# A change to a kernel

A Trainium2 kernel in raw Bass. Each change is traced through the code before it is run; then its result is given, and at the end why.

## The kernel

This version passes the check below. Parts that the changes do not touch are left out, as marked.

~~~python
from contextlib import ExitStack
from math import exp
import concourse.bass as bass
from concourse import mybir
import numpy as np
F32 = mybir.dt.float32
BF16 = mybir.dt.bfloat16
I32 = mybir.dt.int32
U8 = mybir.dt.uint8
ALU = mybir.AluOpType
ACT = mybir.ActivationFunctionType
AX_X = mybir.AxisListType.X
P = 128
B, S, D = 8, 512, 256
TB = S // P
NT = B * TB
KD = D // P
SC = 64
NH, HD = 16, 16
HH = NH // KD
NP = HH // 2
G = 4
GR = P // G
VW = HD + 1
LN_EPS = 1e-5
# ... lines 26 to 32 stand in the diff
def shape_constants():
    p = np.arange(P)
    f = np.float32
    out = {"ident": np.eye(P, dtype=f)}
    row = p % GR
    half = np.arange(2)
    for name, scale in (("of_head8", 64 ** -0.5), ("of_head4", 0.25)):
        out[name] = ((row[:, None] // HD) == half[None, :]).astype(f) * f(scale)
    out["minus_max"] = np.concatenate([-(row[:, None] == (2 * k + p // SC)[None, :]).astype(f) for k in range(KD)], 1)
    out["sums"] = ((p // SC)[:, None] == (np.arange(GR) // HD)[None, :]).astype(f)
    swap = np.zeros((P, P), f)
# ... lines 44 to 46 left out
    inv = (f(1.0) / np.power(f(10000.0), np.arange(0, HD, 2, dtype=f) / f(HD))).astype(f)
    for name, n in (("q", S), ("k", SC)):
        pos = (f(10.0) * (np.arange(n, dtype=f) / f(n))).astype(f)
        ang = (inv[(p % HD) // 2][:, None] * pos[None, :]).astype(f)
        out["cos_" + name] = np.cos(ang).astype(f)
        out["sin_" + name] = np.sin(ang).astype(f)
    q = np.arange(P)
    tok = np.arange(TB)[None, :, None] * P + p[:, None, None]
    out["earlier"] = (np.arange(S)[None, None, :] < tok).astype(f).reshape(P, TB * S)
    out["expert"] = np.broadcast_to(np.arange(8, dtype=f)[None, :], (P, 8)).copy()
    out["before"] = (q[:, None] < q[None, :]).astype(f)
    out["ones"] = np.ones((P, P), f)
    out["batch_slot"] = np.broadcast_to((q[:NT] // TB * 256).astype(f)[None, :], (P, NT)).copy()
    out["token"] = (np.arange(TB)[None, :] * P + p[:, None]).astype(f)
    out["region"] = np.broadcast_to((np.arange(NE) * (B * S + P)).astype(f)[None, :], (P, NE)).copy()
    out["slot_start"] = np.broadcast_to(P * np.arange(MOE_TILES, dtype=f)[None, :], (P, MOE_TILES)).copy()
# ... lines 63 to 66 left out
    at, cols = 0, {}
# ... lines 68 to 85 left out
        self.tensor, self.at, self.end = tensor, first, end
# ... lines 87 to 116 left out
def flamingo_kernel(nc, T, out, stages):
    ctx = ExitStack()
    with ctx:
# ... lines 120 to 124 left out
        def stage_sems(k):
# ... lines 126 to 128 left out
            handles[k % 2] = held = [nc.alloc_semaphore(name=f"held{k}_{num}", num=num) for num in numbers[k % 2]]
# ... lines 130 to 141 left out
        x_all = sb("x_all", [P, NT + TB, D])
# ... lines 143 to 155 left out
        PS = ctx.enter_context(nc.psum_tensor("PS", [P, 8, 512], F32))
        def const(name, rows=P):
            at, n = CONST_AT[name]
            return consts[0:rows, at:at + n]
        ident = const("ident")
# ... lines 161 to 170 left out
        spare = sem("spare")
# ... lines 172 to 176 left out
        for k, name in enumerate(stages):
# ... lines 178 to 182 left out
            half = STAGES.index(name) % 2
            s.w = Carver(mem, half * W_N, (half + 1) * W_N)
# ... lines 185 to 194 left out
            s.gate = tg[:, STAGES.index(name) // 2 + 4 * (STAGES.index(name) % 2):][:, 0:1]
            stage, s.own_sem = stage_sems(k), sem
            s.var_ready, s.rstd_ready, s.ln_ready, s.xnT_psum, s.xnT_ready = (
                stage(f"{name}_{n}") for n in ("var_ready", "rstd_ready", "ln_ready", "xnT_psum", "xnT_ready"))
# ... lines 199 to 204 left out
        def dve_layernorm(dve, order, s, i, last_read=None):
            for t in range(TB):
                order.mark(dve.bn_stats(stats[:, t, :], x_all[:, i * TB + t, :]))
            order.settle()
            dve.sem_inc(spare, 1)
# ... lines 210 to 217 left out
            for t in range(TB):
                dve.tensor_scalar(xn[:, t, :], x_all[:, i * TB + t, :], mean_var[:, t, 0:1], rstd[:, t:t + 1],
# ... lines 220 to 222 left out
        def ln_variance(dve, order, s):
            order.settle()
            dve.sem_inc(spare, 1)
# ... lines 226 to 236 left out
        def stage_start(eng, s):
# ... lines 238 to 241 left out
            if s.k >= 2:
                eng.wait_ge(sems_cleared, s.k - 1)
                eng.sem_inc(spare, 1)
# ... lines 245 to 264 left out
        env.LN_MARKS, env.PS, env.act_copy_xnT, env.const = LN_MARKS, PS, act_copy_xnT, const
        env.ctx2T, env.dve_layernorm, env.ident, env.mean_var = ctx2T, dve_layernorm, ident, mean_var
        env.minus_half, env.nc, env.ones_bf = minus_half, nc, ones_bf
        env.pe_transpose_xn, env.pool_rstd, env.rstd, env.spare = pe_transpose_xn, pool_rstd, rstd, spare
        env.stage_start, env.stats, env.var_eps, env.x_all = stage_start, stats, var_eps, x_all
# ... lines 270 to 272 left out
        def load_x(sp, b):
            sp.dma_start(x_all[:, b * TB:(b + 1) * TB, :], T["x"][b].rearrange("(t p) d -> p t d", p=P)).then_inc(x_loaded[min(b, 2)], 16)
# ... lines 275 to 280 left out
        def _(sp):
            for k, s in enumerate(plans):
# ... lines 283 to 303 left out
                if s.name == "L1_ffn":
                    for entered, at in ((s.sems["up_psum"], 1), (s.xnT_ready, 1), (s.var_ready, 2), (s.rstd_ready, 1)):
# ... lines 306 to 315 left out
        def _(pool):
# ... lines 317 to 324 left out
        def _(act):
# ... lines 326 to 342 left out
        def _(dve):
# ... lines 344 to 347 left out
            dve.sem_inc(zeros_ready, 1)
# ... lines 349 to 355 left out
        def _(pe):
# ... lines 357 to 366 left out
def plan_xattn(s, T, sem, small):
# ... lines 368 to 374 left out
    def weight(w, c):
# ... lines 376 to 406 left out
        s.a.at = s.previous.back_end
# ... lines 408 to 418 left out
    s.sems = {n: sem(f"{s.name}_{n}") for n in (
# ... lines 420 to 430 left out
def wait_for(eng, sem, value):
    if not (isinstance(value, int) and value <= 0):
        eng.wait_ge(sem, value)
# ... lines 434 to 443 left out
    turn(B, 0, ahead=False, drain=True)
# ... lines 445 to 449 left out
def xattn_pe(pe, e, s):
    PS, nc = e.PS, e.nc
# ... lines 452 to 488 left out
    def scores(b, f):
# ... lines 490 to 495 left out
        if s.masked:
            for g in range(G):
                row = s.mask_row[g * GR:g * GR + 1, :].rearrange("a (o b s) -> a o b s", o=1, s=SC)[:, :, s.of_turn[b]:s.of_turn[b] + 1, :]
# ... lines 499 to 546 left out
    def project_out(b, t):
# ... lines 548 to 551 left out
        if t % 2 == 1:
            last.then_inc(s.sems["y_psum"], 1)
# ... lines 554 to 563 left out
    def logits(b):
        if b == 0:
            pe.wait_ge(m.small_loaded, 16 * 3)
# ... lines 567 to 579 left out
        nc.tensor.matmul(out, e.const("before"), m.picked[:, TB * NE:(2 * TB + 1) * NE], start=True, stop=False)
# ... lines 581 to 591 left out
        now, before, old, route, place = turn_of(s, n)
# ... lines 593 to 681 left out
def plan_units(s, T, sem, small):
# ... lines 683 to 685 left out
    u.rows = T["unit_rows"].rearrange("(b t p) d -> b p t d", p=P, t=TB)
    c = Carver(small, 0, MOE_N)
    u.sum, u.minus_mean, u.ssq, u.rstd, u.n2 = (c.take(NT) for _ in range(5))
    u.rnorm, u.scale, u.norm, u.shift, u.raw, u.dots = (c.take(NT) for _ in range(6))
# ... lines 690 to 692 left out
    u.sems = {n: sem(f"{s.name}_unit_{n}") for n in ("summed", "mean", "squared", "scaled", "ready", "product", "dot", "dots")}
    u.stored = [sem(f"{s.name}_unit_stored{h}") for h in range(2)]
    return u
def units_sync(sp, e, s):
    u = s.units
    for b in range(EARLY_UNITS):
        if b == 3:
            sp.wait_ge(s.xnT_psum, KD * B)
            sp.wait_ge(u.stored[0], 16)
            sp.dma_start(e.xn[:], u.rows[0]).then_inc(s.next.parts[0].sems["loaded"], 16)
        sp.wait_ge(u.sems["ready"], TB * (b + 1))
        sp.dma_start(u.rows[b], u.unit[:, b % 2, :, :]).then_inc(u.stored[b % 2], 16)
def unit_rows(act, e, u, b):
    act.wait_ge(u.sems["scaled"], b + 1)
    for t in range(TB):
        n = b * TB + t
        e.nc.scalar.activation(u.unit[:, b % 2, t, :], e.x_all[:, n, :], ACT.Identity, bias=u.shift[:, n:n + 1],
                             scale=u.scale[:, n:n + 1]).then_inc(u.sems["ready"], 1)
# ... lines 711 to 715 left out
def product(pool, e, u, b):
    pool.wait_ge(u.stored[b % 2], 16 * (b // 2 + 1))
    tiles = u.unit[:, b % 2, :, :]
    e.nc.gpsimd.tensor_tensor(tiles, tiles, u.token.rearrange("p (o d) -> p o d", o=1).broadcast_to([P, TB, D]), ALU.mult)\
        .then_inc(u.sems["product"], 1)
def dots(pool, e, u, b):
    c = slice(b * TB, (b + 1) * TB)
    pool.wait_ge(u.sems["dot"], TB * (b + 1))
    e.nc.gpsimd.tensor_tensor(u.dots[:, c], u.raw[:, c], u.norm[:, c], ALU.mult).then_inc(u.sems["dots"], 1)
def xattn_act(act, order, e, s):
    PS, nc = e.PS, e.nc
# ... lines 727 to 730 left out
    for f in range(KD):
        act.wait_ge(s.sems["k_psum"], f + 1)
        nc.scalar.activation(s.kT[:, f, :], PS[:, s.k_bank + f, :], ACT.Identity, bias=s.bk[:, f:f + 1]).then_inc(s.sems["k_ready"], 1)
# ... lines 734 to 737 left out
    def query(b, f):
# ... lines 739 to 742 left out
        nc.scalar.activation(s.raw[:, f, :] if s.rope else s.qT[:, b % 3, f, :], PS[:, BANK_M + f, :], ACT.Identity,
# ... lines 744 to 754 left out
    def copy_yT(b):
        if b == 0:
            act.wait_ge(m.small_loaded, 16 * 3)
        wait_for(act, m.sems["lr_psum"], b)
        for k in range(KD):
            act.wait_ge(m.sems["yT_psum"], KD * b + k + 1)
            nc.scalar.activation(yT[:, k, :], PS[:, routing_bank(b) + k, :], ACT.Identity, scale=m.rms_w[:, k:k + 1])\
# ... lines 762 to 770 left out
    def ratios(b):
        act.wait_ge(m.sems["diff_ready"], b + 1)
        wait_for(act, m.sems["meta_ready"], b - 1)
        nc.scalar.activation(m.ratio[:, b % 2, :], m.diff[:, b % 2, :], ACT.Exp).then_inc(m.sems["ratio_ready"], 1)
    def normalised(b):
        act.wait_ge(m.sems["norm_ready"], 3 * (b + 1))
        if b >= Y_BUFS:
            act.wait_ge(m.scattered_s[b % Y_BUFS], 16 * 2 * TB * (b // Y_BUFS))
        for t in range(TB):
            nc.scalar.activation(m.y_rows[b % Y_BUFS][:, t, 0:D], e.x_all[:, b * TB + t, :], ACT.Identity,
                                 bias=m.shift[:, b % 2, t:t + 1], scale=m.scale[:, b % 2, t:t + 1]).then_inc(m.sems["y_ready"], 1)
    def residual(b):
        for t in range(TB):
            tile = e.x_all[:, b * TB + t, :]
            nc.scalar.activation(tile, tile, ACT.Identity, bias=m.res_shift[:, b % 2, t:t + 1],
# ... lines 786 to 792 stand in the diff
        for t in range(TB):
            nc.scalar.activation(e.xn[:, t, :], e.x_all[:, b * TB + t, :], ACT.Identity,
                                 bias=m.xn_shift[:, b * TB + t:b * TB + t + 1], scale=s.rstd[:, b * TB + t:b * TB + t + 1]).then_inc(s.ln_ready, 1)
    u = s.units
    def unit_sums(b):
        act.wait_ge(e.x_updated, s.x_before + TB * (b + 1))
        wait_for(act, u.sems["dot"], TB * (b - 1))
        for t in range(TB):
            n = b * TB + t
            nc.scalar.activation(u.unit[:, b % 2, t, :], e.x_all[:, n, :], ACT.Copy, accum_out=u.sum[:, n:n + 1])\
                .then_inc(u.sems["summed"], 1)
    def unit_squares(b):
        act.wait_ge(u.sems["mean"], b + 1)
        for t in range(TB):
            n = b * TB + t
            nc.scalar.activation(u.unit[:, b % 2, t, :], e.x_all[:, n, :], ACT.Square, bias=u.minus_mean[:, n:n + 1],
# ... lines 809 to 828 left out
        now, before, old, route, place = turn_of(s, n)
# ... lines 830 to 877 left out
def xattn_dve(dve, order, e, s):
    PS = e.PS
    handed = s.handed if s.front else None
    def stats(b):
# ... lines 882 to 885 left out
        for t in range(TB):
            order.mark(dve.bn_stats(e.stats[:, t, :], e.x_all[:, s.of_turn[b] * TB + t, :]))
# ... lines 888 to 891 left out
        c = slice(b * TB, (b + 1) * TB)
        dve.tensor_scalar(s.var_eps[:, c], s.mean_var[:, c, 1], LN_EPS, None, ALU.add).then_inc(s.var_ready, 1)
    def apply(b):
        dve.wait_ge(s.rstd_ready, b + 1)
        wait_for(dve, s.xnT_psum, KD * b)
        for t in range(TB):
            n = b * TB + t
            dve.tensor_scalar(e.xn[:, t, :], e.x_all[:, s.of_turn[b] * TB + t, :], s.mean_var[:, n, 0:1], s.rstd[:, n:n + 1],
# ... lines 900 to 939 left out
    dve.sem_inc(s.sems["keys"], 1)
    def place_values(p):
# ... lines 942 to 946 left out
        for h in range(2):
            r = slice(h * SC, (h + 1) * SC)
# ... lines 949 to 972 left out
    def add_out(b):
        dve.wait_ge(s.sems["biased"], b + 1)
        for t in range(TB):
            dve.wait_ge(s.sems["y_psum"], 2 * b + t // 2 + 1)
            tile = e.x_all[:, s.of_turn[b] * TB + t, :]
            dve.scalar_tensor_tensor(tile, PS[:, BANK_M + 1 - t // 2, (t % 2) * D:(t % 2 + 1) * D], s.gate, tile, ALU.mult, ALU.add)\
# ... lines 979 to 1005 left out
    def shares(b):
        dve.wait_ge(m.sems["ratio_ready"], b + 1)
        wait_for(dve, m.sems["meta_ready"], b - 1)
# ... lines 1009 to 1011 left out
    def pick_experts(b):
# ... lines 1013 to 1019 left out
        wait_for(dve, m.sems["meta_ready"], b - 1)
# ... lines 1021 to 1068 left out
    dve.tensor_scalar(s.gbo, s.bo, s.gate, None, ALU.mult).then_inc(s.sems["setup"], 1)
# ... lines 1070 to 1074 left out
    for n in range(B + 1 if s.front else s.turns):
        now, before, old, route, place = turn_of(s, n)
# ... lines 1077 to 1107 left out
        if s.handed and not handed and n == 1:
            add_back(dve, e, s.handed, B - 1)
            dve.wait_ge(s.handed.sems["merged"], TB * B)
            dve.sem_inc(e.x_updated, NT)
# ... lines 1112 to 1142 left out
def xattn_pool(pool, order, e, s):
# ... lines 1144 to 1170 left out
    def add_bias(b):
        pool.wait_ge(s.ln_ready, TB * (b + 1))
        tiles = e.x_all[:, s.of_turn[b] * TB:(s.of_turn[b] + 1) * TB, :]
# ... lines 1174 to 1183 left out
    def row_ends(b):
# ... lines 1185 to 1192 left out
        pool.sem_inc(m.sems["meta_ready"], 1)
    def scatter(b, first, end):
        if b == 0 and first == 0:
            pool.wait_ge(m.filled, 16 * (NE + 1))
        pool.wait_ge(m.sems["slots"], b + 1)
        pool.wait_ge(m.sems["meta_ready"], b + 1)
# ... lines 1199 to 1207 left out
    def unit_scales(b):
# ... lines 1209 to 1218 left out
        nc.gpsimd.tensor_tensor(u.shift[:, c], u.minus_mean[:, c], u.scale[:, c], ALU.mult).then_inc(u.sems["scaled"], 1)
# ... lines 1220 to 1261 left out
        now, before, old, route, place = turn_of(s, n)
# ... lines 1263 to 1287 left out
OF_SLOT = (B - 1,) + tuple(range(B - 1))
def plan_ffn1(s, T, sem, small):
# ... lines 1290 to 1301 left out
    s.a.at = s.previous.recip_end
    s.xng, s.hT = take(TB, D), take(KD, S)
    s.a.at = s.previous.a.at
    s.hn, s.gb2, s.half_gate = take(TB, D), take(D), take(1)
    s.sems = {n: sem(f"{s.name}_{n}") for n in (
# ... lines 1307 to 1311 left out
def ffn1_pe(pe, e, s):
    PS, nc = e.PS, e.nc
    x = s.next
    def up(i, n):
# ... lines 1316 to 1320 left out
        last.then_inc(s.sems["up_psum"], 1)
    def down(i, t):
# ... lines 1323 to 1366 left out
def ffn1_act(act, order, e, s):
    PS, nc = e.PS, e.nc
    x = s.next
    act.wait_ge(s.weights_loaded, 16 * len(s.loads))
    def front(i):
        for k in range(KD):
            act.wait_ge(s.xnT_psum, KD * i + k + 1)
            nc.scalar.activation(s.hT[:, k, :], PS[:, k, :], ACT.Identity, bias=s.beta[:, k:k + 1],
                                 scale=s.gamma[:, k:k + 1]).then_inc(s.xnT_ready, 1)
    def silu(i, n):
        act.wait_ge(s.sems["up_psum"], KF * i + n + 1)
        if n == 0:
            wait_for(act, s.sems["down_psum"], TB * i)
        nc.scalar.activation(s.yT[:, n, :], PS[:, 2 + n % 2, :], ACT.Silu, bias=s.b1[:, n:n + 1]).then_inc(s.sems["y_ready"], 1)
# ... lines 1381 to 1436 left out
    PS = e.PS
# ... lines 1438 to 1475 left out
def ffn1_pool(pool, order, e, s):
# ... lines 1477 to 1484 left out
    gate = s.gate.rearrange("p (o d) -> p o d", o=1).broadcast_to([P, TB, D])
    bias = s.gb2.rearrange("p (o d) -> p o d", o=1).broadcast_to([P, TB, D])
    for i in range(B):
        tiles = e.x_all[:, OF_SLOT[i] * TB:(OF_SLOT[i] + 1) * TB, :]
        pool.wait_ge(s.sems["hn_ready"], TB * (i + 1))
        nc.gpsimd.tensor_tensor(s.xng, e.xn[:], gate, ALU.mult).then_inc(s.sems["residual"], 1)
# ... lines 1491 to 1493 left out
        nc.gpsimd.tensor_tensor(tiles, tiles, s.xng, ALU.add).then_inc(s.sems["residual"], 1)
# ... lines 1495 to 1500 left out
def plan_xattn2(s, T, sem, small):
# ... lines 1502 to 1510 left out
    s.a.at = s.a.at + KF * S
    take = s.a.take
    s.keep, s.bias = take(TB, SC), take(TB, SC)
    s.rows = take(TB, D)
# ... lines 1515 to 1521 left out
    s.maxes, s.sums, s.scale = take(TB), take(TB), take(TB)
    s.probsT = take(TB, P)
    s.handed = s.previous
    s.sems = {n: sem(f"{s.name}_{n}") for n in (
# ... lines 1526 to 1529 left out
def xattn2_keys(pe, e, s):
    pe.wait_ge(e.sems_cleared, s.k - 1)
    pe.sem_inc(e.spare, 1)
# ... lines 1533 to 1545 left out
        last = e.nc.tensor.matmul(e.PS[:, 4 + f % 2, :], lhsT, s.kT[:, k, :], start=k == 0, stop=k == KD - 1)
# ... lines 1547 to 1576 left out
        last = e.nc.tensor.transpose(e.PS[0:SC, X2_BANK_PT, t * P:(t + 1) * P], s.probs[:, t, :], e.ident)
    last.then_inc(s.sems["pT_psum"], 1)
def xattn2_out(pe, e, s, j, bank=0):
    pe.wait_ge(s.sems["pT_ready"], j + 1)
    for t in range(TB):
        last = e.nc.tensor.matmul(e.PS[:, bank + t // 2, t % 2 * D:(t % 2 + 1) * D], s.probsT[0:SC, t, :], s.v[0:SC, OF_SLOT[j], :],
                                  start=True, stop=True)
        if t % 2 == 1:
            last.then_inc(s.sems["out_psum"], 1)
def xattn2_copy_keys(act, e, s):
    act.wait_ge(e.sems_cleared, s.k - 1)
    act.sem_inc(e.spare, 1)
    act.wait_ge(s.weights_loaded, 16 * len(s.loads))
    for f in range(KD):
        act.wait_ge(s.sems["k_psum"], f + 1)
        e.nc.scalar.activation(s.kT[:, f, :], e.PS[:, 4 + f, :], ACT.Identity, bias=s.bk[:, f:f + 1]).then_inc(s.sems["k_ready"], 1)
# ... lines 1593 to 1607 left out
def xattn2_masks(dve, order, e, s):
    dve.wait_ge(e.sems_cleared, s.k - 1)
    dve.sem_inc(e.spare, 1)
# ... lines 1611 to 1629 left out
def xattn2_power(pool, e, s, j):
    if j == 0:
        pool.wait_ge(e.sems_cleared, s.k - 1)
        pool.sem_inc(e.spare, 1)
# ... lines 1634 to 1663 left out
def xattn2_add(dve, e, s, j, bank=0):
# ... lines 1665 to 1685 left out
    xattn2_out(pe, e, s, j, bank=4)
# ... lines 1687 to 1692 left out
def xattn2_last_act(act, order, e, s):
# ... lines 1694 to 1698 left out
    for n, g in enumerate((0, 2, 1)):
        if g == 1:
            e.act_copy_xnT(act, f, 1)
        for m in range(KD):
            act.wait_ge(f.sems["gate_psum"], KD * n + m + 1)
# ... lines 1704 to 1716 left out
    xattn2_add(dve, e, s, j, bank=4)
# ... lines 1718 to 1724 left out
def plan_ffn2(s, T, sem, small):
    s.w.at = s.w.at + 2 * KD * FF
    take = s.w.take
    s.wx = [take(KD, D) for _ in GATES]
    s.wc = [take(KD, D) for _ in GATES]
    s.wo, s.uo = take(KD, D), take(KD, D)
    s.w.at = s.previous.previous.w.at
# ... lines 1732 to 1743 left out
    s.a.at = s.a.end - (NT + TB) * D
    s.own = take(NT, D)
    s.last = take(TB, D)
    s.var_ready, s.rstd_ready, s.ln_ready, s.xnT_psum, s.xnT_ready = (
        s.own_sem(f"{s.name}_own_{n}") for n in ("var_ready", "rstd_ready", "ln_ready", "xnT_psum", "xnT_ready"))
    s.sems = {n: s.own_sem(f"{s.name}_{n}") for n in (
        "gate_psum", "gate_ready", "c_ready", "own_psum", "own_ready", "last_psum", "last_ready", "sum_ready", "pool_sum", "tanh_ready")}
# ... lines 1751 to 1760 left out
def ffn2_gate_of_state(pe, e, s, g):
    for m in range(KD):
# ... lines 1763 to 1765 left out
        last.then_inc(s.sems["gate_psum"], 1)
def ffn2_own(pe, e, s, t):
    for k in range(KD):
        last = e.nc.tensor.matmul(e.PS[:, t // 2, (t % 2) * D:(t % 2 + 1) * D], e.xnT[:, k, t * P:(t + 1) * P],
                                  s.wo[:, k, :], start=k == 0, stop=k == KD - 1)
    last.then_inc(s.sems["own_psum"], 1)
def ffn2_pe(pe, e, s):
    PS, nc = e.PS, e.nc
# ... lines 1774 to 1797 left out
def ffn2_act(act, order, e, s):
    NG = 3 * KD
    with act.Fori(1, B) as i:
        act.wait_ge(s.sems["c_ready"], i + 1)
        for g in range(3):
            for m in range(KD):
                act.wait_ge(s.sems["gate_psum"], NG * i + KD * g + m + 1)
# ... lines 1805 to 1818 left out
        last = e.PS[:, 2:4, :].rearrange("p b (t d) -> p (b t) d", d=D)
# ... lines 1820 to 1831 left out
def tail_add(dve, e, f, b):
    dve.wait_ge(f.sems["tanh_ready"], b + 1)
    tiles = e.x_all[:, b * TB:(b + 1) * TB, :]
    dve.scalar_tensor_tensor(tiles, f.own[:, b * TB:(b + 1) * TB, :], f.gate, tiles, ALU.mult, ALU.add).then_inc(e.x_updated, TB)
# ... lines 1836 to 1843 left out
def ffn2_state(dve, order, e, s, i):
# ... lines 1845 to 1847 left out
    dve.wait_ge(s.sems["gate_psum"], NG * (i + 1))
# ... lines 1849 to 1866 left out
SLOT_ROWS = NE * RE + NE * P
Y_BUFS = 3
def plan_routing(s, T, sem, small):
    m = Names()
    m.T = T
    c = Carver(small, 0, MOE_N)
    m.hT = c.take(2, KE, P)
    h = Carver(small, 0, c.at)
    m.y_rows = [s.w.take(TB, ROW_N), s.w.take(TB, ROW_N), h.take(TB, ROW_N)]
    m.gate_w, m.rms_w = c.take(KD, NE), c.take(KD)
    m.stats, m.mean_var = c.take(TB, 6), c.take(TB, 2)
    m.var, m.rstd, m.minus_half, m.minus_gate = c.take(2, TB), c.take(2, 2, TB), c.take(2 * TB), c.take(1)
    m.scale = m.rstd[:, :, 1, :]
# ... lines 1880 to 1886 left out
    m.none, m.region_end = c.take(NE), c.take(NE)
    m.diff, m.ratio, m.share = c.take(2, TB), c.take(2, TB), c.take(2, TB)
    m.weight = c.take(TB)
    m.xn_shift = c.take(NT)
    m.slot = c.take(2 * TB)
    m.slot_u = c.take(2, 2 * TB).bitcast(mybir.dt.uint32)
    m.small = c
    m.sems = {n: sem(f"{s.name}_{n}") for n in (
# ... lines 1895 to 1902 stand in the diff
    m = s.front
    for x in range(NE):
# ... lines 1905 to 1910 stand in the diff
    s.front = f = s.previous.front
    first = W_N - 2 * E_N
    assert first >= 0 and first + NE * E_N <= 2 * W_N + A_N
    s.experts = s.mem[:, first:first + NE * E_N].rearrange("p (e n) -> p e n", e=NE)
    s.expert_loads = [(s.experts[:, (e + 2) % NE, :], T["L3_ffn_experts"][e]) for e in range(NE)]
    s.loads = s.expert_loads[:2]
    s.small_loads = [(f.gate_w, T["L3_ffn_gate_w"].rearrange("p (k n) -> p k n", k=KD)),
                     (f.rms_w, T["L3_ffn_rms_w"]),
                     (T["out"][B * S:B * S + P, :], T["trash_rows"][0:P, 0:D])]
    c = f.small
    s.hT = f.hT
    s.count, s.pad, s.room, s.padcum = c.take(NE), c.take(NE), c.take(NE), c.take(NE)
    s.needs = c.take(FIRST_TILES).bitcast(I32)
    s.enough = c.take(FIRST_TILES)
    s.tile_expert, s.tile_tmp = c.take(MOE_TILES), c.take(MOE_TILES)
# ... lines 1926 to 1933 stand in the diff
    s.early_sync_program, s.sync_program = moe_early_sync, moe_sync
    s.pe, s.act, s.dve, s.pool = moe_pe, moe_act, moe_dve, moe_pool
def moe_buffers(e, s):
# ... lines 1937 to 1943 stand in the diff
    m.hT = s.hT
    m.wide = e.x_all[:, NT:NT + TB, :].rearrange("p t d -> p (t d)")[:, 0:MOE_TILES * NE].rearrange("p (j n) -> p j n", n=NE)
    return m
def routing_yT(e):
    return e.x_all[:, NT:NT + TB, :].rearrange("p t d -> p (t d)").rearrange("p (k n) -> p k n", k=KD)
def moe_early_sync(sp, e, s):
    for dst, src in s.small_loads:
        sp.dma_start(dst, src).then_inc(s.front.small_loaded, 16)
    sp.dma_start(*s.expert_loads[5]).then_inc(s.expert_loaded_s[3], 16)
def moe_sync(sp, e, s):
# ... lines 1954 to 1956 left out
    for batches in (B - 1, B):
        all_scattered(sp, s.front, batches)
        sp.sem_inc(s.front.rows_here, 1)
    sp.wait_ge(s.weights_loaded, 32)
    sp.sem_inc(s.experts_here, 1)
    for x in range(2, NE):
        if x == NE - 1:
            sp.wait_ge(s.row_loaded_s[2], 16)
            sp.dma_start(*s.expert_loads[7]).then_inc(s.expert_loaded_s[5], 16)
        sp.wait_ge(s.expert_loaded_s[x - 2], 16)
        sp.sem_inc(s.experts_here, 1)
# ... lines 1968 to 1973 stand in the diff
    pe.wait_ge(s.sems["tiles_ready"], 1)
    def expert(j):
        return pe.value_load(s.tile_slot[0:1, j:j + 1], min_val=0, max_val=NE - 1)
    def turn_rows(j):
# ... lines 1978 to 2020 stand in the diff
        if j + 1 < MOE_TILES:
# ... lines 2022 to 2028 stand in the diff
    m = moe_buffers(e, s)
    f = s.front
    def load(j):
        if j < FIRST_TILES:
            needs = act.value_load(s.needs[0:1, j:j + 1], min_val=1, max_val=2)
            act.wait_ge(f.rows_here, needs)
            act.sem_inc(e.spare, 1)
        if j == FIRST_TILES:
            act.wait_ge(s.sems["tiles_ready"], 2)
            act.wait_ge(f.rows_here, 2)
        row = act.value_load(s.tile_row[0:1, j:j + 1], min_val=0, max_val=SLOT_ROWS - P)
        if j >= 4:
            act.wait_ge(s.sems["rowT_psum"], j - 3)
            act.wait_ge(s.sems["meta_ready"], 2 * (j - 3))
# ... lines 2043 to 2063 stand in the diff
        load(j)
    copy_row(0)
    for j in range(MOE_TILES):
        if 1 <= j and j + 2 < MOE_TILES:
            load(j + 2)
        silu(j)
        if j + 1 < MOE_TILES:
            copy_row(j + 1)
        if j >= 1:
            result(j - 1)
    result(MOE_TILES - 1)
def moe_dve(dve, order, e, s):
    PS = e.PS
# ... lines 2077 to 2081 left out
    def wide(ap, axis, shape):
# ... lines 2083 to 2089 left out
    def table(a, b):
        shape = [P, b - a, NE]
        starts, tiles, tmp = e.const("slot_start")[:, a:b], m.wide[:, a:b, :], s.tile_tmp[:, a:b]
        step(dve.tensor_tensor(tiles, wide(starts, 1, shape), wide(s.padcum, 0, shape), ALU.is_ge))
        step(dve.tensor_reduce(s.tile_expert[:, a:b], tiles, AX_X, ALU.add))
        order.mark(dve.tensor_scalar(s.tile_expert[:, a:b], s.tile_expert[:, a:b], NE - 1.0, None, ALU.min))
        step(dve.tensor_tensor(tiles, tiles, wide(s.room, 0, shape), ALU.mult))
        step(dve.tensor_reduce(tmp, tiles, AX_X, ALU.add))
        step(dve.tensor_tensor(tmp, tmp, starts, ALU.add))
        step(dve.tensor_copy(s.tile_row[:, a:b], tmp))
        if a == 0:
            order.mark(dve.tensor_tensor(f.ahead, f.ahead, f.none, ALU.max))
            step(dve.tensor_scalar(tmp, tmp, float(P), None, ALU.add))
            step(dve.tensor_tensor(tiles, wide(tmp, 1, shape), wide(f.ahead, 0, shape), ALU.is_le))
            step(dve.tensor_reduce(s.enough, tiles, AX_X, ALU.add))
            step(dve.tensor_tensor(s.enough, s.enough, s.tile_expert[:, a:b], ALU.add))
            step(dve.tensor_scalar(s.needs, s.enough, -1.0, NE + 1.0, ALU.mult, ALU.add))
        step(dve.tensor_scalar(tmp, s.tile_expert[:, a:b], NE - 2.0, -float(NE), ALU.is_ge, ALU.mult))
# ... lines 2108 to 2129 stand in the diff
        wait_for(dve, s.added_s, 16 * (j - 3))
        dve.scalar_tensor_tensor(s.part[:, r], row[:, D + 1:D + 2], s.tile_expert[:, j:j + 1], row[:, D + 3:D + 4],
                                 ALU.is_equal, ALU.mult).then_inc(s.sems["meta_part"], 1)
        dve.tensor_copy(s.token[:, r], row[:, D:D + 1].bitcast(mybir.dt.uint32)).then_inc(s.sems["meta_ready"], 1)
# ... lines 2134 to 2149 stand in the diff
        nc.gpsimd.indirect_dma_start(s.T["out"], bass.IndirectOffsetOnAxis(s.token[:, j % 4:j % 4 + 1], 0),
                                     m.result[:, j % 4, :], None, compute_op=ALU.add).then_inc(s.added_s, 16)
    pool.wait_ge(s.added_s, 16 * MOE_TILES)
CH, CD = 8, 64
CT = CH * CD // P
NQ = 256
QT = NQ // P
ROUTE_STEPS = 50
# ... lines 2158 to 2160 left out
def plan_colt(s, T, sem, small):
    s.T = T
    take = s.w.take
    s.wq, s.wk, s.wv, s.wo, s.gamma = [], [], [], [], []
    for part in ("light", "heavy"):
        for lst, n in ((s.wq, "wq"), (s.wk, "wk"), (s.wv, "wv")):
            w = take(KD, CH * CD)
            lst.append(w)
            s.loads.append((w, T[f"L0_ffn_{n}_{part}"].rearrange("p (k n) -> p k n", k=KD)))
        w = take(CT, D)
        s.wo.append(w)
        s.loads.append((w, T[f"L0_ffn_wo_{part}"].rearrange("p (k n) -> p k n", k=CT)))
        g = take(KD)
        s.gamma.append(g)
        s.loads.append((g, T[f"L0_ffn_gamma_{part}"]))
# ... lines 2176 to 2184 left out
    s.a.at = s.a.end - TB * S
    s.earlier = s.a.take(TB, S)
# ... lines 2187 to 2201 left out
    s.sems = {n: sem(f"{s.name}_{n}") for n in (
# ... lines 2203 to 2206 left out
    s.scattered_s = [s.own_sem(f"{s.name}_scattered{h}") for h in range(2)]
    s.gathered_s = s.own_sem(f"{s.name}_gathered")
    s.parts = []
    for part in ("light", "heavy"):
        heavy = part == "heavy"
        names = ("loaded", "xT_psum", "xT_ready", "k_psum", "k_ready", "v_psum", "v_ready", "q_psum", "q_ready", "scores",
                 "max_ready", "exp_ready", "norm_ready", "pT_psum", "pT_ready0", "pT_ready1", "pv_psum", "oT_ready", "y_psum")\
            + (("q_loaded", "qx_psum", "qx_ready", "y_ready") if heavy else ("recip_ready",))
        p = Names()
        p.heavy, p.sems = heavy, {n: sem(f"{s.name}_{part}_{n}") for n in names}
# ... lines 2217 to 2237 left out
def colt_sync(sp, e, s):
# ... lines 2239 to 2243 left out
    for r in range(NR // (TB * P)):
        sp.dma_start(s.T["routed_out"][r * TB * P:(r + 1) * TB * P, :].rearrange("(t p) d -> p t d", p=P),
                     e.x_all[:, NT:NT + TB, :]).then_inc(s.sems["zero_rows"], 16)
    sp.dma_start(s.T["routed_out"][NR:NR + P, :], e.x_all[:, NT, :]).then_inc(s.sems["zero_rows"], 16)
# ... lines 2248 to 2291 left out
def heavy_out(pe, e, s, i, qt):
# ... lines 2293 to 2298 left out
        last = e.nc.tensor.matmul(e.PS[:, BANK_Y, 0:D], s.hoT[:, i % 2, m, qt * P:(qt + 1) * P], s.wo[1][:, m, :],
                                  start=m == 0, stop=m == CT - 1)
    last.then_inc(heavy.sems["y_psum"], 1)
def add_back(dve, e, s, i):
    dve.wait_ge(s.gathered_s, 16 * TB * (i + 1))
    for t in range(TB):
        tile = e.x_all[:, (B - 1 - i) * TB + t, :]
        dve.tensor_tensor(tile, tile, s.back[:, t, :], ALU.add).then_inc(s.sems["merged"], 1)
def gather_back(pool, e, s, i):
    pool.wait_ge(s.sems["results_stored"], 16 * (i + 1))
    wait_for(pool, s.sems["merged"], TB * i)
    for t in range(TB):
        at = (B - 1 - i) * TB + t
        e.nc.gpsimd.indirect_dma_start(s.back[:, t, :], None, s.T["routed_out"],
                                       bass.IndirectOffsetOnAxis(s.from_u[:, at:at + 1], 0)).then_inc(s.gathered_s, 16)
def colt_pe(pe, e, s):
    PS, nc = e.PS, e.nc
# ... lines 2316 to 2319 left out
    def turn_x(p, i):
        pe.wait_ge(p.sems["loaded"], 16 * (i if p.heavy else i + 1))
        for k in range(KD):
# ... lines 2323 to 2325 left out
            for t in range(TB):
                last = nc.tensor.transpose(PS[:, bank, t * P:(t + 1) * P], e.xn[:, t, k * P:(k + 1) * P], e.ident)
# ... lines 2328 to 2362 left out
    def queries(p, j):
# ... lines 2364 to 2369 left out
        x, wide = (s.hxT, NQ) if p.heavy else (e.xnT, S)
# ... lines 2371 to 2431 left out
    def light_out(n):
# ... lines 2433 to 2438 left out
        last.then_inc(light.sems["y_psum"], 1)
# ... lines 2440 to 2501 left out
def colt_act(act, order, e, s):
    PS, nc = e.PS, e.nc
# ... lines 2504 to 2519 left out
    def copy_queries(p, j):
        wide = NQ if p.heavy else S
# ... lines 2522 to 2557 left out
    act.dma_start(s.units.rows[B - 1], s.units.unit[:, (B - 1) % 2, :, :]).then_inc(s.units.stored[(B - 1) % 2], 16)
# ... lines 2559 to 2585 left out
    for u in range(HEAVY_STEPS + 3):
# ... lines 2587 to 2607 left out
        if u > 2 * CT and qt < QT:
            act.wait_ge(heavy.sems["y_psum"], QT * i + qt + 1)
            wait_for(act, s.sems["results_stored"], 16 * i)
            nc.scalar.activation(s.hy[:, qt, :], PS[:, BANK_Y, 0:D], ACT.Copy, scale=s.gate).then_inc(heavy.sems["y_ready"], 1)
def colt_dve(dve, order, e, s):
    PS = e.PS
# ... lines 2614 to 2663 left out
    def rank_tile(t):
        row = s.row_scores[:, t // TB * S:(t // TB + 1) * S]
# ... lines 2666 to 2703 left out
    def add_light(n):
        dve.wait_ge(light.sems["y_psum"], n + 1)
        tile = e.x_all[:, n, :]
        dve.scalar_tensor_tensor(tile, PS[:, BANK_Y, 0:D], s.gate, tile, ALU.mult, ALU.add).then_inc(s.sems["light_x"], 1)
# ... lines 2708 to 2721 left out
    for j in range(LIGHT_STEPS):
# ... lines 2723 to 2771 left out
        if j == LIGHT_STEPS // 2 - 1:
            order.settle()
            dve.sem_inc(s.sems["cd_final"], 1)
# ... lines 2775 to 2794 left out
def colt_pool(pool, order, e, s):
    nc = e.nc
    light, heavy = s.parts
    u, c = s.units, slice((B - 1) * TB, NT)
# ... lines 2799 to 2805 left out
    def scatter(n):
# ... lines 2807 to 2810 left out
        at = (B - 1 - i) * TB + t
        nc.gpsimd.indirect_dma_start(s.T["routed_in"], bass.IndirectOffsetOnAxis(s.to_u[:, at:at + 1], 0),
# ... lines 2813 to 2831 left out
def rows(w):
    k, n = w.shape
    return np.ascontiguousarray(w.reshape(k // P, P, n).transpose(1, 0, 2).reshape(P, -1))
def cols(b):
    return np.ascontiguousarray(b.reshape(-1, P).T)
def lay_out(i):
    i = {k: np.asarray(v) for k, v in i.items()}
    t = {"x": i["x"], "ctx_1024": i["ctx_1024"], "g_xattn": i["g_xattn"], "g_ffn": i["g_ffn"]}
    t["consts"] = np.zeros((P, CONST_N), np.float32)
# ... lines 2841 to 2844 left out
        at, n = CONST_AT[name]
        t["consts"][:, at:at + n] = a
    t["mask_L0"] = i["mask_BxS2_bf1"].view(np.uint8).reshape(1, -1)
    t["mask_L1"] = i["mask_Bx1x1xS2_ff1"].reshape(1, -1)
    for L in ("L0", "L1"):
        t[f"mask_of_key_{L}"] = np.tile(t[f"mask_{L}"].reshape(B, SC).T, (2, 1))
# ... lines 2851 to 2855 left out
    for L, (wq, wk, wv, wo, bq, bk, bv, bo) in xa.items():
        for n, w in (("wq", wq), ("wk", wk), ("wv", wv), ("wo", wo)):
            t[f"{L}_xattn_{n}"] = rows(w)
        t[f"{L}_xattn_bq"], t[f"{L}_xattn_bk"] = cols(bq), cols(bk)
        t[f"{L}_xattn_bv"], t[f"{L}_xattn_bo"] = bv.reshape(1, -1), bo.reshape(1, -1)
    for part in ("light", "heavy"):
        wkv = i[f"L0_ffn_wkv_{part}"]
        if part == "light":
# ... lines 2864 to 2867 left out
        for n, w in (("wq", i[f"L0_ffn_wq_{part}"]), ("wk", wk), ("wv", wv), ("wo", i[f"L0_ffn_wo_{part}"])):
            t[f"L0_ffn_{n}_{part}"] = rows(w)
        t[f"L0_ffn_gamma_{part}"] = cols(i[f"L0_ffn_gamma_{part}"])
    t["L0_ffn_q_routing_token"] = i["L0_ffn_q_routing_token"].reshape(1, -1)
    t["L1_ffn_q1"], t["L1_ffn_q2"] = rows(i["L1_ffn_fc1_q"]), rows(i["L1_ffn_fc2_q"])
    t["L1_ffn_sc1"], t["L1_ffn_sc2"] = i["L1_ffn_fc1_scales"].reshape(1, -1), i["L1_ffn_fc2_scales"].reshape(1, -1)
    t["L1_ffn_b1"], t["L1_ffn_b2"] = cols(i["L1_ffn_fc1_bias"]), i["L1_ffn_fc2_bias"].reshape(1, -1)
    t["L1_ffn_gamma"], t["L1_ffn_beta"] = cols(i["L1_ffn_ln_gamma"]), cols(i["L1_ffn_ln_beta"])
    t["mask_L2"] = i["mask_SxS2_ik1"]
    t["L2_xattn_wq"] = rows(i["L2_xattn_Wq"])
    t["L2_xattn_wk"], t["L2_xattn_wv"] = rows(i["L2_xattn_Wk"].T), rows(i["L2_xattn_Wv"].T)
    t["L2_xattn_bq"], t["L2_xattn_bk"] = cols(i["L2_xattn_bq"]), cols(i["L2_xattn_bk"])
    t["L2_xattn_bv"] = i["L2_xattn_bv"].reshape(1, -1)
    for g in ("f", "i", "c", "o"):
        t[f"L2_ffn_w{g}"], t[f"L2_ffn_u{g}"] = rows(i[f"L2_ffn_w{g}"].T), rows(i[f"L2_ffn_u{g}"].T)
# ... lines 2883 to 2893 stand in the diff
    t["trash_rows"][:, D] = (B * S + np.arange(RE) % P).astype(np.int32).view(np.float32)
    t["L2_ffn_in_c"] = cols(i["L2_ffn_in_c"])
    return t
def declare_and_write(nc, tensors, stages):
    arrays = {f"in_{n}": np.ascontiguousarray(a) for n, a in tensors.items()}
    T = {n[3:]: nc.dram_tensor(n, a.shape, mybir.dt.from_np(a.dtype), kind="ExternalInput").ap() for n, a in arrays.items()}
    T["out"] = nc.dram_tensor("out_x", (B * S + P, D), F32, kind="ExternalOutput").ap()
    for n, shape in (("slots", (SLOT_ROWS, ROW_N)), ("unit_rows", (B * S, D)),
                     ("row_scores", (B * S,)), ("routed_in", (2 * NR, D)), ("routed_out", (NR + P, D))):
        T[n] = nc.dram_tensor(n, shape, F32, kind="Internal").ap()
# ... lines 2904 to 2911 left out
~~~

## The check

Each version is built for the chip and then run in the instruction-level simulator with its race detector on. The run must end, and the outputs must be finite and agree with the reference within bounds. A version can fail by a data race, a semaphore race, a deadlock, NaN or inf, wrong values, a read of memory that it has not written, or a refusal by the build. The simulator fills memory that was never written with NaN and refuses most reads of bytes that still belong to an earlier tile.

## Change 1, to the kernel above

~~~diff
--- before.py
+++ after.py
@@ -26,7 +26,8 @@
 STAGES = ["L0_xattn", "L0_ffn", "L1_xattn", "L1_ffn", "L2_xattn", "L2_ffn", "L3_xattn", "L3_ffn"]
 NE, DE = 8, 704
 KE = -(-DE // P)
-HE = DE // 2
+FULL = DE // P
+WIDE = 2 * DE
 MOE_TILES = 2 * B * S // P + NE - 1
 E_N = 2 * KD * DE + KE * D
 MOE_N = 3400
@@ -786,7 +787,7 @@
                                  scale=m.res_scale[:, b % 2, t:t + 1]).then_inc(m.sems["residual"], 1)
         act.wait_ge(m.sems["residual"], TB * (b + 1))
         act.dma_start(m.T["out"][b * S:(b + 1) * S, :].rearrange("(t p) d -> p t d", p=P),
-                      e.x_all[:, b * TB:(b + 1) * TB, :]).then_inc(m.out_stored, 16)
+                      e.x_all[:, b * TB:(b + 1) * TB, :]).then_inc(m.out_early if b < OUT_EARLY else m.out_stored, 16)
     def apply_norm(b):
         act.wait_ge(m.sems["xn_shift"], b + 1)
         wait_for(act, s.xnT_psum, KD * b)
@@ -1895,8 +1896,8 @@
         "norm_var", "norm_rstd", "norm_ready", "y_ready", "residual", "yT_psum", "yT_ready", "lr_psum", "lr_ready",
         "xn_shift", "diff_ready", "ratio_ready", "share_ready", "picked", "ranks_psum", "ranks_ready", "slots", "meta_ready")}
     m.scattered_s = [s.own_sem(f"{s.name}_scattered{k}") for k in range(Y_BUFS)]
-    m.out_stored, m.small_loaded, m.rows_here, m.filled = (
-        s.own_sem(f"{s.name}_{n}") for n in ("out_stored", "small_loaded", "rows_here", "filled"))
+    m.out_early, m.out_stored, m.small_loaded, m.rows_here, m.filled = (
+        s.own_sem(f"{s.name}_{n}") for n in ("out_early", "out_stored", "small_loaded", "rows_here", "filled"))
     s.early_sync_program = fill_rows
     return m
 def fill_rows(sp, e, s):
@@ -1905,6 +1906,9 @@
         sp.dma_start(m.T["slots"][x * RE:(x + 1) * RE, :], m.T["trash_rows"]).then_inc(m.filled, 16)
     sp.dma_start(m.T["slots"][NE * RE:SLOT_ROWS, :], m.T["trash_rows"][0:SLOT_ROWS - NE * RE, :]).then_inc(m.filled, 16)
 FIRST_TILES = 8
+OUT_EARLY = 6
+UP_FULL, UP_LAST, GATE_LAST, GATE_FULL = 0, FULL * P, DE, DE + P - DE % P
+H_PARTS = 3
 def plan_moe(s, T, sem, small):
     s.stores = True
     s.T = T
@@ -1926,8 +1930,8 @@
     s.tile_slot, s.tile_row, s.tile_wait = (c.take(MOE_TILES).bitcast(I32) for _ in range(3))
     s.weight, s.part, s.token = c.take(4), c.take(4), c.take(4).bitcast(mybir.dt.uint32)
     s.sems = {n: sem(f"{s.name}_{n}") for n in (
-        "tiles_ready", "rowT_psum", "rowT_ready", "up_psum", "gate_psum", "silu_ready", "meta_part", "meta_ready",
-        "h_ready", "hT_psum", "hT_ready", "y_psum", "y_copied")}
+        "tiles_ready", "weights_ready", "rowT_psum", "rowT_ready", "up_psum", "gate_psum", "silu_ready", "meta_part", "meta_ready",
+        "h_ready", "y_psum", "y_copied")}
     s.row_loaded_s = [sem(f"{s.name}_row_loaded{n}") for n in range(4)]
     s.expert_loaded_s = [s.own_sem(f"{s.name}_expert_loaded{n}") for n in range(2, NE)]
     s.experts_here, s.added_s = [s.own_sem(f"{s.name}_{n}") for n in ("experts_here", "added")]
@@ -1937,7 +1941,8 @@
     m = Names()
     flat = e.ctx2T[:, :, :, :].rearrange("p k b s -> p (k b s)")
     m.rowT = flat[:, 0:2 * D].rearrange("p (b k n) -> p b k n", k=KD, n=P)
-    m.h = flat[:, 2 * D:2 * D + 2 * DE].rearrange("p (b n) -> p b n", n=DE)
+    tiles = e.x_all[:, 0:OUT_EARLY * TB, :].rearrange("p t d -> p (t d)")
+    m.w = tiles[:, 0:2 * KD * WIDE].rearrange("p (b k n) -> p b k n", b=2, k=KD)
     xn = e.xn[:, :, :].rearrange("p t d -> p (t d)")
     m.row = [s.mem[:, 0:ROW_N]] + [xn[:, k * ROW_N:(k + 1) * ROW_N] for k in range(3)]
     m.result = e.xnT[:, :, :].rearrange("p k n -> p (k n)").rearrange("p (b d) -> p b d", d=D)
@@ -1968,6 +1973,9 @@
 def all_scattered(eng, f, batches):
     for k in range(Y_BUFS):
         eng.wait_ge(f.scattered_s[k], 16 * 2 * TB * len(range(k, batches, Y_BUFS)))
+def moe_bank(j, part):
+    return 3 * (j % 2) + part
+MOE_BANK_ROW, MOE_BANK_Y = 6, 7
 def moe_pe(pe, e, s):
     PS, nc = e.PS, e.nc
     m = moe_buffers(e, s)
@@ -1978,43 +1986,36 @@
         pe.wait_ge(s.row_loaded_s[j % 4], 16 * (j // 4 + 1))
         wait_for(pe, s.sems["rowT_ready"], KD * j)
         for k in range(KD):
-            last = nc.tensor.transpose(PS[:, 0, k * P:(k + 1) * P], m.row[j % 4][:, k * P:(k + 1) * P], e.ident)
+            last = nc.tensor.transpose(PS[:, MOE_BANK_ROW, k * P:(k + 1) * P], m.row[j % 4][:, k * P:(k + 1) * P], e.ident)
         last.then_inc(s.sems["rowT_psum"], 1)
+    def hidden(j, part, c, at):
+        for k in range(KD):
+            last = nc.tensor.matmul(PS[:, moe_bank(j, part), c * P:(c + 1) * P], m.w[:, j % 2, k, at:at + P], m.rowT[:, j % 2, k, :],
+                                    start=k == 0, stop=k == KD - 1)
+        return last
     def widen(j):
-        w = s.experts[:, bass.ds(expert(j), 1), :]
-        here = pe.value_load(s.tile_wait[0:1, j:j + 1], min_val=1, max_val=NE - 1)
-        pe.wait_ge(s.experts_here, here)
-        pe.sem_inc(e.spare, 1)
+        pe.wait_ge(s.sems["weights_ready"], j + 1)
         pe.wait_ge(s.sems["rowT_ready"], KD * (j + 1))
-        wait_for(pe, s.sems["h_ready"], 2 * j)
-        for g in range(2):
-            for half in range(2):
-                for k in range(KD):
-                    at = (g * KD + k) * DE + half * HE
-                    last = nc.tensor.matmul(PS[:, 1 + 2 * g + half, 0:HE], m.rowT[:, j % 2, k, :], w[:, :, at:at + HE],
-                                            start=k == 0, stop=k == KD - 1)
-                last.then_inc(s.sems["gate_psum"] if g else s.sems["up_psum"], 1)
-    def turn_hidden(j):
-        pe.wait_ge(s.sems["h_ready"], 2 * (j + 1))
-        wait_for(pe, s.sems["hT_ready"], 2 * j)
-        for n in range(KE):
-            wide = min(P, DE - n * P)
-            last = nc.tensor.transpose(PS[0:wide, 5 + n // 4, (n % 4) * P:(n % 4 + 1) * P],
-                                       m.h[:, j % 2, n * P:n * P + wide], e.ident)
-            if n in (3, KE - 1):
-                last.then_inc(s.sems["hT_psum"], 1)
+        wait_for(pe, s.sems["h_ready"], H_PARTS * (j - 1))
+        for n in range(FULL - 1):
+            last = hidden(j, 0, n, UP_FULL + n * P)
+        last.then_inc(s.sems["up_psum"], 1)
+        hidden(j, 1, 0, UP_FULL + (FULL - 1) * P)
+        hidden(j, 1, 1, UP_LAST)
+        hidden(j, 1, 2, GATE_FULL + (FULL - 1) * P).then_inc(s.sems["up_psum"], 1)
+        for n in range(FULL - 1):
+            last = hidden(j, 2, n, GATE_FULL + n * P)
+        last.then_inc(s.sems["gate_psum"], 1)
     def narrow(j):
         w = s.experts[:, bass.ds(expert(j), 1), :]
-        pe.wait_ge(s.sems["hT_ready"], 2 * (j + 1))
+        pe.wait_ge(s.sems["h_ready"], H_PARTS * (j + 1))
         wait_for(pe, s.sems["y_copied"], j)
         for n in range(KE):
-            at = 2 * KD * DE + n * D
-            last = nc.tensor.matmul(PS[:, 7, 0:D], m.hT[:, j % 2, n, :], w[:, :, at:at + D], start=n == 0, stop=n == KE - 1)
+            at = KD * WIDE + n * D
+            last = nc.tensor.matmul(PS[:, MOE_BANK_Y, 0:D], m.hT[:, j % 2, n, :], w[:, :, at:at + D], start=n == 0, stop=n == KE - 1)
         last.then_inc(s.sems["y_psum"], 1)
     turn_rows(0)
     for j in range(MOE_TILES):
-        if j >= 1:
-            turn_hidden(j - 1)
         if j == FIRST_TILES:
             pe.wait_ge(s.sems["tiles_ready"], 2)
         widen(j)
@@ -2022,7 +2023,6 @@
             turn_rows(j + 1)
         if j >= 1:
             narrow(j - 1)
-    turn_hidden(MOE_TILES - 1)
     narrow(MOE_TILES - 1)
 def moe_act(act, order, e, s):
     PS, nc = e.PS, e.nc
@@ -2043,21 +2043,25 @@
         act.dma_start(m.row[j % 4], s.T["slots"][bass.ds(row, P), :]).then_inc(s.row_loaded_s[j % 4], 16)
     def copy_row(j):
         act.wait_ge(s.sems["rowT_psum"], j + 1)
-        wait_for(act, s.sems["gate_psum"], 2 * (j - 1))
+        wait_for(act, s.sems["gate_psum"], j - 1)
         for k in range(KD):
-            nc.scalar.activation(m.rowT[:, j % 2, k, :], PS[:, 0, k * P:(k + 1) * P], ACT.Identity, scale=f.rms_w[:, k:k + 1])\
+            nc.scalar.activation(m.rowT[:, j % 2, k, :], PS[:, MOE_BANK_ROW, k * P:(k + 1) * P], ACT.Identity,
+                                 scale=f.rms_w[:, k:k + 1])\
                 .then_inc(s.sems["rowT_ready"], 1)
     def silu(j):
-        for half in range(2):
-            act.wait_ge(s.sems["up_psum"], 2 * j + half + 1)
-            wait_for(act, s.sems["hT_psum"], 2 * (j - 1))
-            nc.scalar.activation(m.h[:, j % 2, half * HE:(half + 1) * HE], PS[:, 1 + half, 0:HE], ACT.Silu)\
-                .then_inc(s.sems["silu_ready"], 1)
+        act.wait_ge(s.sems["up_psum"], 2 * j + 1)
+        wait_for(act, s.sems["y_psum"], j - 1)
+        nc.scalar.activation(m.hT[:, j % 2, 0:FULL - 1, :], PS[:, moe_bank(j, 0), :].rearrange("p (n t) -> p n t", t=P), ACT.Silu)\
+            .then_inc(s.sems["silu_ready"], 1)
+        act.wait_ge(s.sems["up_psum"], 2 * j + 2)
+        nc.scalar.activation(m.hT[:, j % 2, FULL - 1, :], PS[:, moe_bank(j, 1), 0:P], ACT.Silu).then_inc(s.sems["silu_ready"], 1)
+        nc.scalar.activation(m.hT[0:DE % P, j % 2, FULL, :], PS[0:DE % P, moe_bank(j, 1), P:2 * P], ACT.Silu)\
+            .then_inc(s.sems["silu_ready"], 1)
     def result(j):
         act.wait_ge(s.sems["y_psum"], j + 1)
         act.wait_ge(s.sems["meta_ready"], 2 * (j + 1))
         wait_for(act, s.added_s, 16 * (j - 3))
-        nc.scalar.activation(m.result[:, j % 4, :], PS[:, 7, 0:D], ACT.Identity, scale=s.weight[:, j % 4:j % 4 + 1])\
+        nc.scalar.activation(m.result[:, j % 4, :], PS[:, MOE_BANK_Y, 0:D], ACT.Identity, scale=s.weight[:, j % 4:j % 4 + 1])\
             .then_inc(s.sems["y_copied"], 1)
     act.wait_ge(s.sems["tiles_ready"], 1)
     for j in range(3):
@@ -2108,22 +2112,31 @@
         order.mark(dve.scalar_tensor_tensor(s.tile_slot[:, a:b], s.tile_expert[:, a:b], 2.0, tmp, ALU.add, ALU.add))
         step(dve.tensor_scalar(s.tile_wait[:, a:b], s.tile_expert[:, a:b], 1.0, None, ALU.max))
         dve.sem_inc(s.sems["tiles_ready"], 1)
+    def copy_weights(j):
+        expert = dve.value_load(s.tile_slot[0:1, j:j + 1], min_val=0, max_val=NE - 1)
+        here = dve.value_load(s.tile_wait[0:1, j:j + 1], min_val=1, max_val=NE - 1)
+        dve.wait_ge(s.experts_here, here)
+        dve.sem_inc(e.spare, 1)
+        wait_for(dve, s.sems["gate_psum"], j - 1)
+        dve.tensor_copy(m.w[:, j % 2, :, :].rearrange("p k n -> p (k n)"),
+                        s.experts[:, bass.ds(expert, 1), 0:KD * WIDE].rearrange("p o n -> p (o n)"))\
+            .then_inc(s.sems["weights_ready"], 1)
     step(dve.memset(m.hT[DE % P:P, :, KE - 1, :], 0.0))
     table(0, FIRST_TILES)
+    dve.wait_ge(f.out_early, 16 * OUT_EARLY)
+    copy_weights(0)
     table(FIRST_TILES, MOE_TILES)
     def multiply(j):
-        for half in range(2):
-            dve.wait_ge(s.sems["gate_psum"], 2 * j + half + 1)
-            dve.wait_ge(s.sems["silu_ready"], 2 * j + half + 1)
-            h = m.h[:, j % 2, half * HE:(half + 1) * HE]
-            dve.tensor_tensor(h, PS[:, 3 + half, 0:HE], h, ALU.mult).then_inc(s.sems["h_ready"], 1)
-    def copy_hidden(j):
-        wait_for(dve, s.sems["y_psum"], j)
-        dve.wait_ge(s.sems["hT_psum"], 2 * j + 1)
-        dve.tensor_copy(m.hT[:, j % 2, 0:4, :], PS[:, 5, :].rearrange("p (n t) -> p n t", t=P)).then_inc(s.sems["hT_ready"], 1)
-        dve.wait_ge(s.sems["hT_psum"], 2 * j + 2)
-        dve.tensor_copy(m.hT[:, j % 2, 4, :], PS[:, 6, 0:P]).then_inc(e.spare, 1)
-        dve.tensor_copy(m.hT[0:DE % P, j % 2, 5, :], PS[0:DE % P, 6, P:2 * P]).then_inc(s.sems["hT_ready"], 1)
+        h = m.hT[:, j % 2, :, :]
+        dve.wait_ge(s.sems["silu_ready"], H_PARTS * (j + 1))
+        dve.tensor_tensor(h[:, FULL - 1, :], PS[:, moe_bank(j, 1), 2 * P:3 * P], h[:, FULL - 1, :], ALU.mult)\
+            .then_inc(s.sems["h_ready"], 1)
+        r = slice(0, DE % P)
+        dve.tensor_tensor(h[r, FULL, :], PS[DE % P:P, moe_bank(j, 1), P:2 * P], h[r, FULL, :], ALU.mult)\
+            .then_inc(s.sems["h_ready"], 1)
+        dve.wait_ge(s.sems["gate_psum"], j + 1)
+        dve.tensor_tensor(h[:, 0:FULL - 1, :], PS[:, moe_bank(j, 2), :].rearrange("p (n t) -> p n t", t=P), h[:, 0:FULL - 1, :],
+                          ALU.mult).then_inc(s.sems["h_ready"], 1)
     def weigh(j):
         row, r = m.row[j % 4], slice(j % 4, j % 4 + 1)
         dve.wait_ge(s.row_loaded_s[j % 4], 16 * (j // 4 + 1))
@@ -2134,16 +2147,16 @@
         dve.wait_ge(s.sems["meta_part"], j + 1)
         dve.tensor_tensor(s.weight[:, r], s.part[:, r], row[:, D + 2:D + 3], ALU.add).then_inc(s.sems["meta_ready"], 1)
     for j in range(MOE_TILES):
-        if j >= 1:
-            copy_hidden(j - 1)
+        if j + 1 < MOE_TILES:
+            copy_weights(j + 1)
         multiply(j)
         weigh(j)
-    copy_hidden(MOE_TILES - 1)
 def moe_pool(pool, order, e, s):
     nc = e.nc
     m = moe_buffers(e, s)
     f = s.front
-    pool.wait_ge(f.out_stored, 16 * B)
+    pool.wait_ge(f.out_early, 16 * OUT_EARLY)
+    pool.wait_ge(f.out_stored, 16 * (B - OUT_EARLY))
     for j in range(MOE_TILES):
         pool.wait_ge(s.sems["y_copied"], j + 1)
         wait_for(pool, s.added_s, 16 * j)
@@ -2883,11 +2896,12 @@
         t[f"L2_ffn_b{g}"] = i["L2_ffn_bo"].reshape(1, -1) if g == "o" else cols(i[f"L2_ffn_b{g}"])
     ex = np.zeros((NE, P, E_N), np.float32)
     for e in range(NE):
-        ex[e, :, 0:KD * DE] = rows(i["L3_ffn_W1"][e].T)
-        ex[e, :, KD * DE:2 * KD * DE] = rows(i["L3_ffn_W2"][e].T)
+        up, gate = i["L3_ffn_W1"][e].T, i["L3_ffn_W2"][e].T
+        full = FULL * P
+        ex[e, :, 0:KD * WIDE] = rows(np.concatenate([up, gate[:, full:], gate[:, :full]], 1))
         down = np.zeros((KE * P, D), np.float32)
         down[:DE] = i["L3_ffn_W3"][e].T
-        ex[e, :, 2 * KD * DE:] = rows(down)
+        ex[e, :, KD * WIDE:] = rows(down)
     t["L3_ffn_experts"] = ex
     t["L3_ffn_gate_w"], t["L3_ffn_rms_w"] = rows(i["L3_ffn_gate_w"].T), cols(i["L3_ffn_rms_w"])
     t["trash_rows"] = np.zeros((RE, ROW_N), np.float32)
~~~

### Trace

1. The hunks in order.
 - Constants: `HE` goes; `FULL` = 704//128 = 5 and `WIDE` = 1408 arrive.
 - `residual` sends its store to `out_early` for b<6, else `out_stored`; one new own semaphore.
 - New constants: `UP_FULL`=0, `UP_LAST`=640, `GATE_LAST`=704, `GATE_FULL`=704+64=768, `H_PARTS`=3.
 - Stage semaphores: `weights_ready` added, `hT_psum` and `hT_ready` removed.
 - `moe_buffers`: `m.h` leaves ctx2T; `m.w` is laid over x_all tiles 0 to 21.
 - PE: banks become 6 (row), 7 (y) and 3*(j%2)+part; hidden values come out already transposed; `turn_hidden` goes.
 - ACT: `silu` writes `hT` in three pieces; `copy_row` counts one `gate_psum` per tile.
 - DVE: `copy_weights` added, `multiply` works in place in `hT`, `copy_hidden` goes.
 - Pool waits on both store semaphores; the host reorders expert columns.

2. Does the column order match the slices? `rows(np.concatenate([up, gate[:, full:], gate[:, :full]], 1))` gives, per k, up at 0..703, gate 640..703 at 704..767, gate 0..639 at 768..1407. `hidden(j, 1, 1, UP_LAST)` takes 640..767: up's last 64 on output partitions 0..63, gate's last 64 on 64..127. `GATE_FULL + (FULL - 1) * P` = 1280 ends at 1408, gate chunk 4. Parts 0 and 2 hold chunks 0..3 of up and gate. Each pair multiplied has the same hidden index. The down weights begin at 2*1408 = 2816 = 2*KD*DE, so E_N = 4352 still fits exactly.

3. Shapes and accumulation: the stationary operand is [128,128] of `m.w`, the moving operand `m.rowT[:, j % 2, k, :]` is [128,128], so the result is hidden by token, which `narrow` needs as its stationary operand. Four chunks share a bank. The Trainium skill says that `first_mm` clears the bits of the whole bank, and warns of two groups open at once. Here k=0 and k=1 of chunk c finish before chunk c+1 starts, so a clear meets only closed groups and leaves data alone.

4. Space and bytes of `m.w`: 2*2*1408 = 5632 floats against 6*4*256 = 6144. It stays inside batches 0..5; `m.wide` starts at tile NT=32, and batches 6 and 7 are tiles 24..31. Could a store still read those tiles? DVE runs `dve.wait_ge(f.out_early, 16 * OUT_EARLY)` = 96, and exactly six DMAs add 16 each, so 96 means all landed. Each was issued after `act.wait_ge(m.sems["residual"], TB * (b + 1))`, after the ACT rewrite of the tile. Earlier ACT reads are ahead of the rewrite in ACT's strict FIFO. This overwrite is closed by that wait.

5. Does DVE read its registers too early? `value_load` of `tile_slot` and `tile_wait` follows `table(0, FIRST_TILES)`, whose last line is a `step` and then `sem_inc(tiles_ready)`. The body of `step` is left out; PE loads `tile_slot`, and ACT `needs` and `tile_row`, after that sequencer increment, so their order rests on the same settling. Tiles 8 and up are first loaded by DVE in the loop (j+1=8 at j=7), after the second table.

6. Expert bytes: `dve.wait_ge(s.experts_here, here)` with here = max(expert,1). The count is 1 when experts 0 and 1 have landed, then x for expert x. `narrow` lost no wait it had, but `widen` lost its own. `narrow(j)` waits `h_ready` 3(j+1), incremented by DVE after `copy_weights(j)` passed that wait, so the order carries through.

7. Weight slots: `copy_weights(0)` and `(1)` wait for -1 and 0, skipped. `copy_weights(2)` waits gate_psum 1, meaning widen(0) ended, since MATMULs complete in order and the increment sits on the last one. `copy_weights(70)` waits 69, widen(68), the last user of slot 0. PE reads slot j%2 after `weights_ready` j+1.

8. PSUM slots. widen(2) rewrites banks 0..2 after `h_ready` 3: all multiplies of tile 0, each behind `silu_ready` 3, so both readers are done. Within a tile, ACT reads bank part 0 after up_psum 2j+1 while PE writes part 1. ACT reads part 1 only after 2j+2. DVE reads part 1 only after all three silus, and part 2 only after gate_psum j+1. The skill warns that even two reads in one bank and quadrant collide; ACT's next silu is in the other three banks, and `copy_row` and `result` use 6 and 7. Bank 6 is rewritten after rowT_ready 2j, bank 7 after y_copied j.

9. Banks at entry: old readers of banks 0..6 from L3_xattn? PE waits `tiles_ready` 1, behind DVE's front program, and the first row load, which ACT issues after its own front program. The bank use of that stage's last reads is partly left out; ACT's PSUM copies of the last routing feed results DVE needs before its table.

10. `hT` reuse: silu(2) waits y_psum 1, narrow(0) done. Is `hT` still `y_rows[2]`, laid over it by `Carver(small, 0, c.at)`? That buffer serves batches 2 and 5. ACT's load(0) waits rows_here at least 1, which sp adds after seven batches scattered, including 5. Closed for ACT, and for DVE's multiplies through silu_ready. The memset of partitions 64..127 of chunk 5 is an unchanged line; the new writes to that chunk touch only 0..63, so zeros persist for the 128-row contraction in `narrow`.

11. Operands: `PS[DE % P:P, ...]` starts at 64 while `h[r, FULL, :]` starts at 0, 64 partitions each. The skill's refusal and hang rule concern two SBUF inputs in different quadrants; this has one SBUF tensor and one PSUM tensor, so it is merely held. All writes are fp32. `s.experts[:, bass.ds(expert, 1), 0:KD * WIDE].rearrange("p o n -> p (o n)")` merges a size-1 axis whose step is 4352; the merge is sound arithmetically, though the Trainium skill does not say how the builder treats it.

12. Deadlock by hand. DVE: table, out_early (ACT front, no later dependence), copy_weights(0), second table. If tile 0 needed expert 7, sp waits row_loaded_s[2], which ACT's first three loads give without DVE's second table. ACT's load(8) at j=6 needs tiles_ready 2, already past. Loop, middle j: copy_weights(j+1) wants gate_psum j, which multiply(j-1) already saw. PE does widen(j), turn_rows(j+1), narrow(j-1); ACT does silu(j), copy_row(j+1), result(j-1). turn_rows(j+1) needs copy_row(j), from ACT's previous trip; silu(j) needs narrow(j-2), from PE's previous trip. At j=70 no copy or row remains; narrow(70) and result(70) close.

13. Stores: pool waits 96 and 16*2 = 32, so all eight output stores precede the first accumulate. Other waits on `out_stored`, uses of `HE`, and the semaphore total in left-out lines cannot be judged.

14. Nothing printed fails. The riskiest new access is the DVE write of `m.w` over x_all, closed by `dve.wait_ge(f.out_early, 16 * OUT_EARLY)`; the residual doubt is a builder refusal of the merged dynamic operand or the shifted-partition multiply. The forecast is a pass.

Verdict before the run: it passes the check (chance of passing: 80 in 100).

### Result

The version passed the check. It also gave the right result on a Trainium2 chip.

## Why change 1 passed

A near version failed with a data race:

~~~text
PsumBankConflict: PSUM bank conflict (core 0): Activation READ(PS) and the earlier PE WRITE(PS) both use PSUM bank 1, partitions 0-31, and nothing orders them: the earlier instruction is PE instruction #6528 and engine Activation is only synchronized with PE instructions through #6526.
Prior Instruction I-21916 :  PE Matmult out=[dt.float32@PS_set+768:[[4096, 128], [1, 128]]] in=[dt.float32@ctx2T_set+128:[[2048, 128], [1, 128]], dt.float32@x_all_set+2688:[[9216, 128], [1, 128]]] start_tensor_calc=False stop_tensor_calc=True tile_size=(128, 128) tile_position=(0, 0)  update:S[L3_ffn_gate_psum]++1
[cut]
~~~

From that version to this one (the hunks that bear on the fault; 4 others are left out):

~~~diff
--- before.py
+++ after.py
@@ -2002,6 +2002,6 @@
         last.then_inc(s.sems["up_psum"], 1)
         hidden(j, 1, 0, UP_FULL + (FULL - 1) * P)
-        hidden(j, 1, 1, UP_LAST).then_inc(s.sems["up_psum"], 1)
-        hidden(j, 1, 2, GATE_FULL + (FULL - 1) * P).then_inc(s.sems["gate_psum"], 1)
+        hidden(j, 1, 1, UP_LAST)
+        hidden(j, 1, 2, GATE_FULL + (FULL - 1) * P).then_inc(s.sems["up_psum"], 1)
         for n in range(FULL - 1):
             last = hidden(j, 2, n, GATE_FULL + n * P)
~~~

The riskiest place is bank part 1, where each tile keeps three things side by side: up chunk 4, the mixed `UP_LAST` chunk and gate chunk 4. ACT reads from the first two blocks of 128 columns, and PE writes the third block into the same bank. The line that keeps this right is `hidden(j, 1, 2, GATE_FULL + (FULL - 1) * P).then_inc(s.sems["up_psum"], 1)`: the second `up_psum` comes only after PE's last write to that bank, and `silu` waits `2 * j + 2` before reading it.

The near version put that increment on `hidden(j, 1, 1, UP_LAST)`, so ACT could start reading while the third chunk was still being written. Its message shows the PE write at `PS_set+768`, which is bank 1, columns 256 to 383, updating `L3_ffn_gate_psum`: exactly that chunk. ACT was synchronized only through #6526, two before #6528; that is likely the last matmul of the `UP_LAST` chunk. The columns are disjoint, but the Trainium skill's PSUM page states that two engines on one bank and quadrant collide whatever the columns, and the message names one bank and one quadrant: bank 1, partitions 0-31.

The passing kernel before the change had up in banks 1 and 2 and gate in 3 and 4, so one signal per bank was enough.

The trace in hindsight. The forecast was right. Step 8 decided it: "ACT reads part 1 only after 2j+2", with the increment on the bank's last matmul. It did not say that this increment sits on a gate chunk ACT never reads, which is what the near version got wrong.

Step 6 says "`narrow` lost no wait it had"; the diff takes `hT_ready` out of `narrow` and puts `h_ready` in. Its point about `experts_here` stands.

Steps 5, 9 and 13 leaned on left-out lines. The pass settles step 14's doubt: the build took the merged dynamic operand and the multiply whose PSUM input starts at partition 64. The chip run gave the right result too.

To carry over. When values for two consumers are packed into one PSUM bank and quadrant, and PE does not wait for the first reader before it writes the rest, check that the semaphore releasing the first reader is incremented by the last matmul into that bank and quadrant or a later one, not by the last matmul whose columns it reads.
